# Reworked prologue for the gate and adapter projections, with weight loading, first-block inputs and the adapter's first layer moved into the recurrent loop

A Trainium2 kernel in Tile, reviewed for correctness before it was run.

## The reference

~~~python
import numpy as np
import jax
import jax.numpy as jnp
def _softmax(x, axis=-1):
    return jax.nn.softmax(x, axis=axis)
def _gelu(x):
    return jax.nn.gelu(x, approximate=True)
def _silu(x):
    return jax.nn.silu(x)
def _sigmoid(x):
    return jax.nn.sigmoid(x)
def _layernorm(x, axis=-1, eps=1e-05):
    m = jnp.mean(x, axis=axis, keepdims=True)
    v = jnp.var(x, axis=axis, keepdims=True)
    return (x - m) / jnp.sqrt(v + eps)
def _scatter_add(tgt, idx, src, axis=0):
    return tgt.at[idx].add(src)
def _segment_sum(src, seg, n):
    return jax.ops.segment_sum(src, seg, n)
kernel_name = 'mk_cond_resid_d4_seqx_r2_c4d35f'
def setup_inputs(seed: int=0):
    np.random.seed(seed)
    _w = jnp.asarray
    def _rec_inputs():
        import jax
        import jax.numpy as jnp
        _rk = jax.random.key(seed)
        x = -0.000125 + 0.9999 * jax.random.normal(jax.random.fold_in(_rk, 1), (16, 512, 512), jnp.float32)
        _lenS = 512 - jax.random.randint(jax.random.fold_in(_rk, 7), (16,), 0, max(1, 512 // 4) + 1, jnp.int32)
        _lenS2 = 512 - jax.random.randint(jax.random.fold_in(_rk, 8), (16,), 0, max(1, 512 // 4) + 1, jnp.int32)
        cond_1024 = 0.00782532 + 1.00527 * jax.random.normal(jax.random.fold_in(_rk, 11), (16, 512), jnp.float32)
        return (x, cond_1024)
    x, cond_1024 = _rec_inputs()
    def _L0_cond_setup():
        import jax, jax.numpy as jnp
        import numpy as np
        INV_SQRT2 = 0.7071067811865476
        key = jax.random.key(seed)
        k1, k2, k3, k4 = jax.random.split(key, 4)
        B, N, d = (8, 2048, 512)
        scale = 1.0 / np.sqrt(d)
        return {'v': jax.random.normal(k1, (B, N, d), dtype=jnp.float32), 'q_pool': jax.random.normal(k2, (B, d), dtype=jnp.float32), 'W1': jax.random.normal(k3, (d, d), dtype=jnp.float32) * scale, 'b1': jnp.zeros((d,), dtype=jnp.float32), 'W2': jax.random.normal(k4, (d, d), dtype=jnp.float32) * scale, 'b2': jnp.zeros((d,), dtype=jnp.float32)}
    _L0_cond_all = _L0_cond_setup()
    _L0_cond_in = {k: v for k, v in _L0_cond_all.items() if k in ('W1', 'b1', 'W2', 'b2')}
    del _L0_cond_all
    def _L1_cond_setup():
        import jax, jax.numpy as jnp
        import numpy as np
        import math
        N, T, D, H = (128, 256, 512, 512)
        key = jax.random.key(seed)
        k1, k2, k3, k4 = jax.random.split(key, 4)
        x = jax.random.normal(k1, (N, T, D), dtype=jnp.float32)
        h0 = jax.random.normal(k2, (N, H), dtype=jnp.float32)
        Wx = jax.random.normal(k3, (D, H), dtype=jnp.float32) / math.sqrt(D)
        Wh = jax.random.normal(k4, (H, H), dtype=jnp.float32) / math.sqrt(H)
        b = jnp.zeros((H,), dtype=jnp.float32)
        return {'x': x, 'h0': h0, 'Wx': Wx, 'Wh': Wh, 'b': b}
    _L1_cond_all = _L1_cond_setup()
    _L1_cond_in = {k: v for k, v in _L1_cond_all.items() if k in ('Wx', 'Wh', 'b')}
    del _L1_cond_all
    def _L2_cond_setup():
        import jax, jax.numpy as jnp
        import numpy as np
        EPS = 1e-08
        key = jax.random.key(seed)
        ks = jax.random.split(key, 8)
        B, S, D, H = (8, 1024, 512, 512)
        scale = 1.0 / np.sqrt(D)
        return {'input_seq': jax.random.normal(ks[0], (B, S, D), dtype=jnp.float32), 'initial_hidden': jax.random.normal(ks[1], (B, H), dtype=jnp.float32), 'W_f': jax.random.normal(ks[2], (H, D), dtype=jnp.float32) * scale, 'b_f': jnp.zeros((H,), dtype=jnp.float32), 'W_i': jax.random.normal(ks[3], (H, D), dtype=jnp.float32) * scale, 'b_i': jnp.zeros((H,), dtype=jnp.float32), 'W_h': jax.random.normal(ks[4], (H, D), dtype=jnp.float32) * scale, 'b_h': jnp.zeros((H,), dtype=jnp.float32)}
    _L2_cond_all = _L2_cond_setup()
    _L2_cond_in = {k: v for k, v in _L2_cond_all.items() if k in ('W_f', 'b_f', 'W_i', 'b_i', 'W_h', 'b_h')}
    del _L2_cond_all
    def _L3_cond_setup():
        import jax, jax.numpy as jnp
        import numpy as np
        B, T, D = (128, 32, 512)
        ADA, INTER, RANK = (512, 512, 8)
        LN_EPS = 1e-05
        def _layernorm(x, g, b):
            mu = jnp.mean(x, axis=-1, keepdims=True)
            var = jnp.var(x, axis=-1, keepdims=True)
            return (x - mu) * jax.lax.rsqrt(var + LN_EPS) * g + b
        key = jax.random.key(seed)
        ks = jax.random.split(key, 9)
        return {'x': jax.random.normal(ks[0], (B, T, D), dtype=jnp.float32), 'ada_emb': jax.random.normal(ks[1], (B, ADA), dtype=jnp.float32), 'base_layer': jax.random.normal(ks[2], (D, D), dtype=jnp.float32), 'w1': jax.random.normal(ks[3], (ADA, INTER), dtype=jnp.float32) * 0.02, 'b1': jnp.zeros((INTER,), dtype=jnp.float32), 'w2': jax.random.normal(ks[4], (INTER, 2 * D * RANK), dtype=jnp.float32) * 0.02, 'b2': jnp.zeros((2 * D * RANK,), dtype=jnp.float32), 'ln_g': jnp.ones((ADA,), dtype=jnp.float32), 'ln_b': jnp.zeros((ADA,), dtype=jnp.float32)}
    _L3_cond_all = _L3_cond_setup()
    _L3_cond_in = {k: v for k, v in _L3_cond_all.items() if k in ('base_layer', 'w1', 'b1', 'w2', 'b2', 'ln_g', 'ln_b')}
    del _L3_cond_all
    return {'x': x, 'cond_1024': cond_1024, 'L0_cond_W1': _L0_cond_in['W1'], 'L0_cond_b1': _L0_cond_in['b1'], 'L0_cond_W2': _L0_cond_in['W2'], 'L0_cond_b2': _L0_cond_in['b2'], 'L1_cond_Wx': _L1_cond_in['Wx'], 'L1_cond_Wh': _L1_cond_in['Wh'], 'L1_cond_b': _L1_cond_in['b'], 'L2_cond_W_f': _L2_cond_in['W_f'], 'L2_cond_b_f': _L2_cond_in['b_f'], 'L2_cond_W_i': _L2_cond_in['W_i'], 'L2_cond_b_i': _L2_cond_in['b_i'], 'L2_cond_W_h': _L2_cond_in['W_h'], 'L2_cond_b_h': _L2_cond_in['b_h'], 'L3_cond_base_layer': _L3_cond_in['base_layer'], 'L3_cond_w1': _L3_cond_in['w1'], 'L3_cond_b1': _L3_cond_in['b1'], 'L3_cond_w2': _L3_cond_in['w2'], 'L3_cond_b2': _L3_cond_in['b2'], 'L3_cond_ln_g': _L3_cond_in['ln_g'], 'L3_cond_ln_b': _L3_cond_in['ln_b']}
def reference(x, cond_1024, L0_cond_W1, L0_cond_b1, L0_cond_W2, L0_cond_b2, L1_cond_Wx, L1_cond_Wh, L1_cond_b, L2_cond_W_f, L2_cond_b_f, L2_cond_W_i, L2_cond_b_i, L2_cond_W_h, L2_cond_b_h, L3_cond_base_layer, L3_cond_w1, L3_cond_b1, L3_cond_w2, L3_cond_b2, L3_cond_ln_g, L3_cond_ln_b):
    import jax
    import jax.numpy as jnp
    def _L0_cond_ref(v, q_pool, W1, b1, W2, b2):
        import jax, jax.numpy as jnp
        import numpy as np
        INV_SQRT2 = 0.7071067811865476
        B, N, d = v.shape
        h = jax.nn.silu(q_pool @ W1.T + b1)
        gate = jax.nn.sigmoid(h @ W2.T + b2)[:, None, :]
        levels = int(np.log2(N))
        a = v
        details = []
        for _ in range(levels):
            e, o = (a[:, 0::2], a[:, 1::2])
            details.append((e - o) * INV_SQRT2)
            a = (e + o) * INV_SQRT2
        a = a * gate
        for dc in reversed(details):
            dc = dc * gate
            e = (a + dc) * INV_SQRT2
            o = (a - dc) * INV_SQRT2
            n = e.shape[1]
            a = jnp.stack([e, o], axis=2).reshape(B, 2 * n, d)
        return v + a
    def _L1_cond_ref(x, h0, Wx, Wh, b):
        import jax, jax.numpy as jnp
        import numpy as np
        import math
        N, T, D, H = (128, 256, 512, 512)
        xw = jnp.einsum('ntd,dh->nth', x, Wx) + b
        def step(h_prev, xw_t):
            h_next = jnp.tanh(xw_t + h_prev @ Wh)
            return (h_next, h_next)
        _, hs = jax.lax.scan(step, h0, jnp.swapaxes(xw, 0, 1))
        return jnp.swapaxes(hs, 0, 1)
    def _L2_cond_ref(input_seq, initial_hidden, W_f, b_f, W_i, b_i, W_h, b_h):
        import jax, jax.numpy as jnp
        import numpy as np
        EPS = 1e-08
        forget_gate = jax.nn.sigmoid(jnp.einsum('bsd,hd->bsh', input_seq, W_f) + b_f)
        input_gate = jax.nn.sigmoid(jnp.einsum('bsd,hd->bsh', input_seq, W_i) + b_i)
        gate_sum = forget_gate + input_gate + EPS
        forget_norm = forget_gate / gate_sum
        input_norm = input_gate / gate_sum
        candidate = jnp.einsum('bsd,hd->bsh', input_seq, W_h) + b_h
        new_info = input_norm * candidate
        log_ret = jnp.log(forget_norm + EPS)
        log_cumprod = jnp.cumsum(log_ret, axis=1)
        B, _, H = log_cumprod.shape
        padded = jnp.concatenate([jnp.zeros((B, 1, H), dtype=log_cumprod.dtype), log_cumprod], axis=1)
        scaling = jnp.exp(log_cumprod[:, -1:, :] - padded[:, :-1, :])
        hidden = jnp.cumsum(scaling * new_info, axis=1)
        hidden = hidden + jnp.exp(log_cumprod) * initial_hidden[:, None, :]
        return hidden
    def _L3_cond_ref(x, ada_emb, base_layer, w1, b1, w2, b2, ln_g, ln_b):
        import jax, jax.numpy as jnp
        import numpy as np
        B, T, D = (128, 32, 512)
        ADA, INTER, RANK = (512, 512, 8)
        LN_EPS = 1e-05
        def _layernorm(x, g, b):
            mu = jnp.mean(x, axis=-1, keepdims=True)
            var = jnp.var(x, axis=-1, keepdims=True)
            return (x - mu) * jax.lax.rsqrt(var + LN_EPS) * g + b
        b, t, d = x.shape
        ae = _layernorm(ada_emb, ln_g, ln_b)
        h = jax.nn.gelu(ae @ w1 + b1, approximate=False)
        xw = h @ w2 + b2
        x_a, x_b = jnp.split(xw, 2, axis=-1)
        x_a = x_a.reshape(b, d, RANK)
        x_b = x_b.reshape(b, d, RANK)
        layer = base_layer[None, :, :] + jnp.einsum('bdr,bkr->bdk', x_a, x_b)
        out = jnp.einsum('btc,bco->bto', x, layer)
        return x + out
    x = x + _L0_cond_ref(x, cond_1024, L0_cond_W1, L0_cond_b1, L0_cond_W2, L0_cond_b2)
    x = x + _L1_cond_ref(x, cond_1024, L1_cond_Wx, L1_cond_Wh, L1_cond_b)
    x = x + _L2_cond_ref(x, cond_1024, L2_cond_W_f, L2_cond_b_f, L2_cond_W_i, L2_cond_b_i, L2_cond_W_h, L2_cond_b_h)
    x = x + _L3_cond_ref(x, cond_1024, L3_cond_base_layer, L3_cond_w1, L3_cond_b1, L3_cond_w2, L3_cond_b2, L3_cond_ln_g, L3_cond_ln_b)
    return x
_drawn_inputs = setup_inputs
def setup_inputs(seed=0):
    import zlib
    import numpy as np
    out = dict(_drawn_inputs(seed))
    spreads = {'L0_cond_b1': (0.0, 0.8),
     'L0_cond_b2': (0.0, 0.8),
     'L1_cond_b': (0.0, 0.487),
     'L2_cond_b_f': (0.0, 0.8),
     'L2_cond_b_i': (0.0, 0.8),
     'L2_cond_b_h': (0.0, 0.8),
     'L3_cond_b1': (0.0, 0.507),
     'L3_cond_b2': (0.0, 0.1),
     'L3_cond_ln_g': (1.0, 0.6),
     'L3_cond_ln_b': (0.0, 0.8)}
    factors = {'L2_cond_W_f': 6.925, 'L2_cond_W_i': 7.051, 'L2_cond_W_h': 4.689}
    for name, (base, spread) in spreads.items():
        noise = np.random.default_rng([zlib.crc32(name.encode()), seed]).standard_normal(out[name].shape)
        drawn = base * np.exp(spread * noise) if base else spread * noise
        out[name] = jnp.asarray(drawn.astype(out[name].dtype))
    for name, factor in factors.items():
        out[name] = (out[name] * factor).astype(out[name].dtype)
    return out
~~~

## The kernel before

This version passed the check below.

~~~python
from contextlib import ExitStack
import concourse.bass as bass
import concourse.tile as tile
from concourse import mybir
from concourse.masks import make_identity
from concourse._compat import with_exitstack
F32 = mybir.dt.float32
AF = mybir.ActivationFunctionType
ALU = mybir.AluOpType
P = 128
B, S, D = 16, 512, 512
KC = D // P
R = 8
T = 8
NBLK = S // T
G = T // 2
BP = 2 * B
HP = 3 * B
EPS = 1e-8
LN_EPS = 1e-5
NVEC = 8
(C_L0B1, C_L0B2, C_BF, C_BI, C_BH, C_L3B1, C_LNG, C_LNB) = range(NVEC)
@with_exitstack
def kernel_body(
    ctx: ExitStack,
    tc: tile.TileContext,
    xT: bass.AP,
    cond: bass.AP,
    condT: bass.AP,
    w1T: bass.AP,
    w2T: bass.AP,
    wx: bass.AP,
    wh: bass.AP,
    wfT: bass.AP,
    wiT: bass.AP,
    wcT: bass.AP,
    base: bass.AP,
    l3w1: bass.AP,
    l3w2: bass.AP,
    b2a: bass.AP,
    b2b: bass.AP,
    vecs: bass.AP,
    l1b: bass.AP,
    out: bass.AP,
):
    nc = tc.nc
    PSUM = bass.MemoryType.PSUM
    def chunks(w):
        return w.rearrange("(k p) n -> p k n", p=P)
    def col(which, j):
        return vec_sb[:, which * KC + j : which * KC + j + 1]
    keep = ctx.enter_context(tc.tile_pool(name="keep", bufs=1))
    vec_sb = keep.tile([P, NVEC * KC], F32)
    condT_sb = keep.tile([P, KC, B], F32)
    ident = keep.tile([P, P], F32)
    g2 = keep.tile([P, KC, B], F32)
    hT3 = keep.tile([P, KC, BP], F32)
    b2a_sb = keep.tile([P, P], F32)
    wf_sb = keep.tile([P, KC, D], F32)
    wi_sb = keep.tile([P, KC, D], F32)
    wc_sb = keep.tile([P, KC, D], F32)
    base_sb = keep.tile([P, KC, D], F32)
    dram = ctx.enter_context(tc.tile_pool(name="dram", bufs=1, space=bass.MemoryType.DRAM))
    factor = [dram.tile([B, R, D], F32, name=f"factor_{i}") for i in range(2)]
    rnn = ExitStack()
    rw = rnn.enter_context(tc.tile_pool(name="rw", bufs=1))
    xpool = rnn.enter_context(tc.tile_pool(name="xpool", bufs=3))
    apool = rnn.enter_context(tc.tile_pool(name="apool", bufs=2))
    w2pool = rnn.enter_context(tc.tile_pool(name="w2pool", bufs=1))
    wx_sb = rw.tile([P, KC, D], F32)
    wh_sb = rw.tile([P, KC, D], F32)
    h_even = [rw.tile([P, KC, HP], F32, name=f"h_even_{i}") for i in range(2)]
    h_odd = [rw.tile([P, KC, HP], F32, name=f"h_odd_{i}") for i in range(G)]
    h0 = rw.tile([P, KC, HP], F32)
    nc.gpsimd.memset(hT3, 0.0)
    for h in (h0, *h_even, *h_odd):
        nc.gpsimd.memset(h, 0.0)
    bias_row = rw.tile([P, D], F32)
    ones_row = rw.tile([P, BP], F32)
    nc.gpsimd.memset(bias_row, 0.0)
    nc.gpsimd.memset(ones_row, 0.0)
    nc.gpsimd.memset(ones_row[0:1, :], 1.0)
    nc.scalar.dma_start(
        out=bias_row[0:1, :].rearrange("p (k n) -> p k n", k=KC), in_=l1b.rearrange("(o k) n -> o k n", o=1)
    )
    def load_x(n):
        xb = xpool.tile([P, KC, T, B], F32, tag="xb", name=f"xb_{n}")
        nc.sync.dma_start(
            out=xb.rearrange("p k t b -> p k (t b)"),
            in_=xT[:, n * T : (n + 1) * T, :].rearrange("(k p) t b -> p k (t b)", p=P),
        )
        return xb
    with tc.tile_pool(name="pre", bufs=1, side="right") as pre, tc.tile_pool(
        name="ps_pre", bufs=4, space=PSUM
    ) as ps_pre:
        w1_sb = pre.tile([P, KC, D], F32)
        w2_sb = pre.tile([P, KC, D], F32)
        l3w1_sb = pre.tile([P, KC, D], F32)
        cond_sb = pre.tile([B, D], F32)
        nc.sync.dma_start(out=w1_sb, in_=chunks(w1T))
        nc.scalar.dma_start(out=condT_sb, in_=chunks(condT))
        nc.gpsimd.tensor_copy(h0[:, :, B : 2 * B], condT_sb)
        nc.scalar.dma_start(out=vec_sb, in_=vecs)
        nc.scalar.dma_start(out=w2_sb, in_=chunks(w2T))
        nc.sync.dma_start(out=cond_sb, in_=cond)
        nc.sync.dma_start(out=l3w1_sb, in_=chunks(l3w1))
        xs = [load_x(0), load_x(1)]
        nc.scalar.dma_start(out=wx_sb, in_=chunks(wx))
        nc.sync.dma_start(out=wh_sb, in_=chunks(wh))
        nc.gpsimd.memset(b2a_sb, 0.0)
        for c in range(KC):
            nc.scalar.dma_start(
                out=b2a_sb[c * BP : c * BP + R, :], in_=b2a[:, c, :].rearrange("p r -> r p")
            )
        make_identity(nc, ident)
        def small(w_sb, src, j, name):
            ps = ps_pre.tile([P, B], F32, tag="pre", name=name)
            for k in range(KC):
                nc.tensor.matmul(
                    ps,
                    w_sb[:, k, j * P : (j + 1) * P],
                    src[:, k, :],
                    start=(k == 0),
                    stop=(k == KC - 1),
                )
            return ps
        hq = pre.tile([P, KC, B], F32)
        for j in range(KC):
            ps = small(w1_sb, condT_sb, j, f"hq_{j}")
            nc.scalar.activation(hq[:, j, :], ps, AF.Silu, bias=col(C_L0B1, j))
        gate = pre.tile([P, KC, B], F32)
        for j in range(KC):
            ps = small(w2_sb, hq, j, f"gate_{j}")
            nc.scalar.activation(gate[:, j, :], ps, AF.Sigmoid, bias=col(C_L0B2, j))
        nc.vector.tensor_scalar(g2, gate, 2.0, None, ALU.add)
        stats = pre.tile([B, 6], F32)
        nc.vector.bn_stats(stats, cond_sb)
        mv = pre.tile([B, 2], F32)
        nc.vector.bn_aggr(mv, stats)
        var = pre.tile([B, 1], F32)
        nc.vector.tensor_scalar(var, mv[:, 1:2], LN_EPS, None, ALU.add)
        std = pre.tile([B, 1], F32)
        nc.scalar.activation(std, var, AF.Sqrt)
        rstd = pre.tile([B, 1], F32)
        nc.vector.reciprocal(rstd, std)
        xhat = pre.tile([B, D], F32)
        nc.vector.tensor_scalar(xhat, cond_sb, mv[:, 0:1], rstd, ALU.subtract, ALU.mult)
        aeT = pre.tile([P, KC, B], F32)
        for k in range(KC):
            ps = ps_pre.tile([P, B], F32, tag="pre", name=f"ae_{k}")
            nc.tensor.transpose(ps, xhat[:, k * P : (k + 1) * P], ident[:B, :B])
            nc.vector.tensor_scalar(
                aeT[:, k, :], ps, col(C_LNG, k), col(C_LNB, k), ALU.mult, ALU.add
            )
        for j in range(KC):
            ps = small(l3w1_sb, aeT, j, f"h3_{j}")
            nc.scalar.activation(hT3[:, j, :B], ps, AF.Gelu, bias=col(C_L3B1, j))
    x2pool = ctx.enter_context(tc.tile_pool(name="x2pool", bufs=1, side="right"))
    x2 = x2pool.tile([P, KC, B, S], F32)
    ps_r = rnn.enter_context(tc.tile_pool(name="ps_r", bufs=2, space=PSUM))
    ps_p = rnn.enter_context(tc.tile_pool(name="ps_p", bufs=1, space=PSUM))
    def load_factor(i):
        which, r = divmod(i, R)
        w = [w2pool.tile([P, D], F32, tag="w2", name=f"w2_{i}_{k}", bufs=6) for k in range(KC)]
        for k in range(KC):
            nc.sync.dma_start(out=w[k], in_=l3w2[which, r, k * P : (k + 1) * P, :])
        bias = None
        if which:
            bias = w2pool.tile([P, P], F32, tag="b2b", name=f"b2b_{i}")
            for j in range(KC):
                nc.sync.dma_start(
                    out=bias[j * BP : (j + 1) * BP, :],
                    in_=b2b[r : r + 1, j * P : (j + 1) * P].to_broadcast([BP, P]),
                )
        return w, bias, ps_p.tile([P, P], F32, tag="pf", name=f"pf_{i}")
    def factor_part(loaded, k):
        w, _, ps = loaded
        for j in range(KC):
            nc.tensor.matmul(
                ps[j * BP : (j + 1) * BP, :],
                hT3[:, k, :],
                w[k][:, j * P : (j + 1) * P],
                start=(k == 0),
                stop=(k == KC - 1),
                skip_group_check=True,
            )
    def store_factor(i, loaded):
        which, r = divmod(i, R)
        _, bias, ps = loaded
        got = w2pool.tile([P, P], F32, tag="got", name=f"got_{i}")
        if which:
            nc.vector.tensor_tensor(got, ps, bias, ALU.add)
        else:
            nc.vector.tensor_copy(got, ps)
        for j in range(KC):
            nc.sync.dma_start(
                out=factor[which][:, r, j * P : (j + 1) * P], in_=got[j * BP : j * BP + B, :]
            )
    def gated(xb):
        nc.gpsimd.tensor_tensor(
            xb, xb, g2.unsqueeze(2).to_broadcast([P, KC, T, B]), ALU.mult
        )
    for xb in xs:
        gated(xb)
    def tile_columns(w, j):
        return w.rearrange("p (c q f) -> p q c f", c=KC, f=BP)[:, j]
    def accumulate(pre, g, j, lhsT, w, start=False):
        nc.tensor.matmul(
            pre[j * BP : (j + 1) * BP, g, :],
            lhsT,
            tile_columns(w, j),
            start=start,
            stop=False,
            skip_group_check=True,
        )
    def inputs(n, i, pre):
        g, k = divmod(i, KC)
        for j in range(KC):
            if k == 0:
                accumulate(pre, g, j, ones_row, bias_row, start=(g == 0))
        for j in range(KC):
            accumulate(
                pre, g, j, xs[n][:, k, 2 * g : 2 * g + 2, :].rearrange("p t b -> p (t b)"), wx_sb[:, k, :]
            )
    def fresh(n):
        return ps_r.tile([P, G, P], F32, tag="pre", name=f"pre_{n}")
    pre = fresh(0)
    for i in range(G * KC):
        inputs(0, i, pre)
    h_prev = h0[:, :, B:]
    for n in range(NBLK):
        if n + 1 < NBLK:
            nxt = fresh(n + 1)
        if n + 2 < NBLK:
            xs.append(load_x(n + 2))
            gated(xs[n + 2])
        loaded = load_factor(n - 1) if 1 <= n <= 2 * R else None
        for s in range(T):
            g, odd = divmod(s, 2)
            for k in range(KC):
                for j in range(KC):
                    accumulate(pre, g, j, h_prev[:, k, :], wh_sb[:, k, :])
            if n + 1 < NBLK:
                inputs(n + 1, 2 * s, nxt)
                inputs(n + 1, 2 * s + 1, nxt)
            if loaded and s >= KC:
                factor_part(loaded, s - KC)
            a = apool.tile([P, P], F32, tag="a", name=f"a_{n}_{s}")
            nc.scalar.activation(a, pre[:, g, :], AF.Tanh)
            if odd:
                h = h_odd[g]
                turned, h_prev = h[:, :, :BP], h[:, :, B:]
            else:
                h = h_even[g % 2]
                turned, h_prev = h[:, :, B:], h[:, :, :BP]
            nc.vector.transpose(turned, a.rearrange("p (c f) -> p c f", c=KC))
            if odd:
                at = slice(n * T + 2 * g, n * T + 2 * g + 2)
                nc.gpsimd.tensor_tensor(
                    x2[:, :, :, at].rearrange("p k b t -> p k t b"),
                    xs[n][:, :, 2 * g : 2 * g + 2, :],
                    turned.rearrange("p k (t b) -> p k t b", t=2),
                    ALU.add,
                )
        if loaded:
            store_factor(n - 1, loaded)
        if n == 2:
            nc.sync.dma_start(out=wf_sb, in_=chunks(wfT))
            nc.sync.dma_start(out=wi_sb, in_=chunks(wiT))
            nc.sync.dma_start(out=wc_sb, in_=chunks(wcT))
            nc.sync.dma_start(out=base_sb, in_=chunks(base))
            for k in range(KC):
                diag = base_sb[:, k, k * P : (k + 1) * P]
                nc.vector.scalar_tensor_tensor(diag, ident, 2.0, diag, ALU.mult, ALU.add)
        pre = nxt
    rnn.close()
    x3pool = ctx.enter_context(tc.tile_pool(name="x3pool", bufs=2))
    work = ctx.enter_context(tc.tile_pool(name="work", bufs=2))
    zero = work.tile([P, 1], F32, bufs=1)
    nc.gpsimd.memset(zero, 0.0)
    zeros = zero.to_broadcast([P, S])
    layer = work.tile([P, KC, D], F32, bufs=1)
    ps_g = ctx.enter_context(tc.tile_pool(name="ps_g", bufs=1, space=PSUM))
    ps_o = ctx.enter_context(tc.tile_pool(name="ps_o", bufs=2, space=PSUM))
    def gate_unit(b, j, x3):
        ps = []
        for w_sb, tag, bufs in ((wf_sb, "pf", 1), (wi_sb, "pi", 1), (wc_sb, "pc", 2)):
            p = ps_g.tile([P, S], F32, tag=tag, name=f"{tag}_{b}_{j}", bufs=bufs)
            for k in range(KC):
                nc.tensor.matmul(
                    p,
                    w_sb[:, k, j * P : (j + 1) * P],
                    x2[:, k, b, :],
                    start=(k == 0),
                    stop=(k == KC - 1),
                )
            ps.append(p)
        pf, pi, pc = ps
        f = work.tile([P, S], F32, tag="f", name=f"f_{b}_{j}")
        i = work.tile([P, S], F32, tag="i", name=f"i_{b}_{j}")
        s = work.tile([P, S], F32, tag="s", name=f"s_{b}_{j}")
        nc.scalar.activation(f, pf, AF.Sigmoid, bias=col(C_BF, j))
        nc.scalar.activation(i, pi, AF.Sigmoid, bias=col(C_BI, j))
        nc.vector.scalar_tensor_tensor(s, f, EPS, i, ALU.add, ALU.add)
        nc.vector.reciprocal(s, s)
        nc.vector.tensor_tensor(f, f, s, ALU.mult)
        nc.vector.tensor_scalar(f, f, EPS, None, ALU.add)
        nc.vector.tensor_tensor(i, i, s, ALU.mult)
        nc.vector.scalar_tensor_tensor(i, pc, col(C_BH, j), i, ALU.add, ALU.mult)
        nc.vector.tensor_tensor_scan(
            s[:, ::-1], f[:, ::-1], zeros, 1.0, ALU.mult, ALU.add
        )
        nc.vector.tensor_tensor(i, i, s, ALU.mult)
        nc.vector.tensor_tensor_scan(s, i, zeros, 0.0, ALU.add, ALU.add)
        nc.vector.tensor_tensor_scan(
            f, f, zeros, condT_sb[:, j, b : b + 1], ALU.mult, ALU.add
        )
        nc.gpsimd.tensor_tensor(s, s, f, ALU.add)
        nc.gpsimd.tensor_tensor(x3[:, j, :], s, x2[:, j, b, :], ALU.add)
    def load_layer(b):
        at = work.tile([P, P], F32, tag="at", name=f"at_{b}")
        bt = work.tile([P, D], F32, tag="bt", name=f"bt_{b}")
        for c in range(KC):
            rows = slice(c * BP, c * BP + R)
            nc.sync.dma_start(out=at[rows, :], in_=factor[0][b, :, c * P : (c + 1) * P])
            nc.sync.dma_start(out=bt[rows, :], in_=factor[1][b])
        for c in range(KC):
            rows = slice(c * BP, c * BP + R)
            nc.gpsimd.tensor_tensor(at[rows, :], at[rows, :], b2a_sb[rows, :], ALU.add)
        return at, bt
    def make_layer(b, at, bt, cs):
        for c in cs:
            pl = ps_g.tile([P, D], F32, tag="pl", name=f"pl_{b}_{c}", bufs=2)
            rows = slice(c * BP, c * BP + R)
            nc.tensor.matmul(pl, at[rows, :], bt[rows, :], start=True, stop=True)
            nc.vector.tensor_tensor(layer[:, c, :], pl, base_sb[:, c, :], ALU.add)
    def last_layer(b, x3):
        for t in range(S // P):
            at = slice(t * P, (t + 1) * P)
            po = ps_o.tile([P, D], F32, tag="po", name=f"po_{b}_{t}")
            for k in range(KC):
                nc.tensor.matmul(
                    po, x3[:, k, at], layer[:, k, :], start=(k == 0), stop=(k == KC - 1)
                )
            osb = work.tile([P, D], F32, tag="osb", name=f"osb_{b}_{t}")
            nc.scalar.copy(osb, po)
            nc.sync.dma_start(out=out[b, at, :], in_=osb)
    pending = None
    for b in range(B):
        x3 = x3pool.tile([P, KC, S], F32, tag="x3", name=f"x3_{b}")
        at, bt = load_layer(b)
        for j in range(KC):
            gate_unit(b, j, x3)
            if j == 1 and pending is not None:
                last_layer(*pending)
            if j >= 2:
                make_layer(b, at, bt, (2 * j - 4, 2 * j - 3))
        pending = (b, x3)
    last_layer(*pending)
def kernel(**inputs):
    import numpy as _np
    import concourse.bacc as _bacc
    import concourse.tile as _tile
    from concourse import mybir as _mybir
    from concourse.bass_utils import run_bass_kernel_spmd as _run
    a = {k: _np.asarray(v) for k, v in inputs.items()}
    def columns(v):
        return v.reshape(KC, P).T
    vecs = [
        "L0_cond_b1", "L0_cond_b2", "L2_cond_b_f", "L2_cond_b_i", "L2_cond_b_h",
        "L3_cond_b1", "L3_cond_ln_g", "L3_cond_ln_b",
    ]
    b2 = a["L3_cond_b2"].reshape(2, D, R)
    laid = {
        "xT": a["x"].transpose(2, 1, 0),
        "cond": a["cond_1024"],
        "condT": a["cond_1024"].T,
        "w1T": a["L0_cond_W1"].T,
        "w2T": a["L0_cond_W2"].T,
        "wx": a["L1_cond_Wx"],
        "wh": a["L1_cond_Wh"],
        "wfT": a["L2_cond_W_f"].T,
        "wiT": a["L2_cond_W_i"].T,
        "wcT": a["L2_cond_W_h"].T,
        "base": a["L3_cond_base_layer"],
        "l3w1": a["L3_cond_w1"],
        "l3w2": a["L3_cond_w2"].reshape(D, 2, D, R).transpose(1, 3, 0, 2),
        "b2a": b2[0].reshape(KC, P, R).transpose(1, 0, 2),
        "b2b": b2[1].T,
        "vecs": _np.concatenate([columns(a[v]) for v in vecs], axis=1),
        "l1b": a["L1_cond_b"].reshape(KC, P),
    }
    nc = _bacc.Bacc("TRN2", target_bir_lowering=False, num_devices=1)
    arrays, args = {}, []
    for name, v in laid.items():
        v = _np.ascontiguousarray(v)
        arrays[f"in_{name}_dram"] = v
        args.append(
            nc.dram_tensor(
                f"in_{name}_dram", v.shape, _mybir.dt.from_np(v.dtype), kind="ExternalInput"
            ).ap()
        )
    args.append(
        nc.dram_tensor("out_0_dram", (B, S, D), _mybir.dt.float32, kind="ExternalOutput").ap()
    )
    with _tile.TileContext(nc) as tc:
        kernel_body(tc, *args)
    r = _run(nc, [arrays], core_ids=[0])
    return r.results[0]["out_0_dram"]
~~~

## The change

The change shortens the time before the recurrent loop starts. The two gate layers now use their input (the conditioning vector, then `hq`) as the stationary operand, 32 columns wide, and place the output in four PSUM quadrants. A 32x32 vector transpose then turns the result back to feature-major, and Silu is formed as z times its sigmoid. The adapter's first layer, most of block 0's input projections and the `b2a` loads move into loop trips where there is room, and the startup DMAs are reordered by when they are needed.

~~~diff
--- before.py
+++ after.py
@@ -71,10 +71,13 @@
     wh_sb = rw.tile([P, KC, D], F32)
     h_even = [rw.tile([P, KC, HP], F32, name=f"h_even_{i}") for i in range(2)]
     h_odd = [rw.tile([P, KC, HP], F32, name=f"h_odd_{i}") for i in range(G)]
     h0 = rw.tile([P, KC, HP], F32)
+    aeT = rw.tile([P, KC, BP], F32)
+    nc.gpsimd.memset(h0, 0.0)
+    nc.gpsimd.memset(aeT, 0.0)
     nc.gpsimd.memset(hT3, 0.0)
-    for h in (h0, *h_even, *h_odd):
+    for h in (*h_even, *h_odd):
         nc.gpsimd.memset(h, 0.0)
     bias_row = rw.tile([P, D], F32)
     ones_row = rw.tile([P, BP], F32)
     nc.gpsimd.memset(bias_row, 0.0)
@@ -89,51 +92,29 @@
             out=xb.rearrange("p k t b -> p k (t b)"),
             in_=xT[:, n * T : (n + 1) * T, :].rearrange("(k p) t b -> p k (t b)", p=P),
         )
         return xb
+    def tile_columns(w, j):
+        return w.rearrange("p (c q f) -> p q c f", c=KC, f=BP)[:, j]
+    def vector_of(which):
+        return vec_sb[:, which * KC : (which + 1) * KC].unsqueeze(2).to_broadcast([P, KC, BP])
     with tc.tile_pool(name="pre", bufs=1, side="right") as pre, tc.tile_pool(
-        name="ps_pre", bufs=4, space=PSUM
+        name="ps_pre", bufs=2, space=PSUM
     ) as ps_pre:
         w1_sb = pre.tile([P, KC, D], F32)
         w2_sb = pre.tile([P, KC, D], F32)
-        l3w1_sb = pre.tile([P, KC, D], F32)
         cond_sb = pre.tile([B, D], F32)
+        nc.sync.dma_start(out=condT_sb, in_=chunks(condT))
+        nc.gpsimd.tensor_copy(h0[:, :, B : 2 * B], condT_sb)
+        nc.sync.dma_start(out=cond_sb, in_=cond)
+        nc.sync.dma_start(out=vec_sb, in_=vecs)
         nc.sync.dma_start(out=w1_sb, in_=chunks(w1T))
-        nc.scalar.dma_start(out=condT_sb, in_=chunks(condT))
-        nc.gpsimd.tensor_copy(h0[:, :, B : 2 * B], condT_sb)
-        nc.scalar.dma_start(out=vec_sb, in_=vecs)
-        nc.scalar.dma_start(out=w2_sb, in_=chunks(w2T))
-        nc.sync.dma_start(out=cond_sb, in_=cond)
-        nc.sync.dma_start(out=l3w1_sb, in_=chunks(l3w1))
-        xs = [load_x(0), load_x(1)]
-        nc.scalar.dma_start(out=wx_sb, in_=chunks(wx))
+        nc.sync.dma_start(out=w2_sb, in_=chunks(w2T))
+        xs = [load_x(0)]
+        nc.sync.dma_start(out=wx_sb, in_=chunks(wx))
         nc.sync.dma_start(out=wh_sb, in_=chunks(wh))
-        nc.gpsimd.memset(b2a_sb, 0.0)
-        for c in range(KC):
-            nc.scalar.dma_start(
-                out=b2a_sb[c * BP : c * BP + R, :], in_=b2a[:, c, :].rearrange("p r -> r p")
-            )
+        xs.append(load_x(1))
         make_identity(nc, ident)
-        def small(w_sb, src, j, name):
-            ps = ps_pre.tile([P, B], F32, tag="pre", name=name)
-            for k in range(KC):
-                nc.tensor.matmul(
-                    ps,
-                    w_sb[:, k, j * P : (j + 1) * P],
-                    src[:, k, :],
-                    start=(k == 0),
-                    stop=(k == KC - 1),
-                )
-            return ps
-        hq = pre.tile([P, KC, B], F32)
-        for j in range(KC):
-            ps = small(w1_sb, condT_sb, j, f"hq_{j}")
-            nc.scalar.activation(hq[:, j, :], ps, AF.Silu, bias=col(C_L0B1, j))
-        gate = pre.tile([P, KC, B], F32)
-        for j in range(KC):
-            ps = small(w2_sb, hq, j, f"gate_{j}")
-            nc.scalar.activation(gate[:, j, :], ps, AF.Sigmoid, bias=col(C_L0B2, j))
-        nc.vector.tensor_scalar(g2, gate, 2.0, None, ALU.add)
         stats = pre.tile([B, 6], F32)
         nc.vector.bn_stats(stats, cond_sb)
         mv = pre.tile([B, 2], F32)
         nc.vector.bn_aggr(mv, stats)
@@ -144,27 +125,56 @@
         rstd = pre.tile([B, 1], F32)
         nc.vector.reciprocal(rstd, std)
         xhat = pre.tile([B, D], F32)
         nc.vector.tensor_scalar(xhat, cond_sb, mv[:, 0:1], rstd, ALU.subtract, ALU.mult)
-        aeT = pre.tile([P, KC, B], F32)
         for k in range(KC):
-            ps = ps_pre.tile([P, B], F32, tag="pre", name=f"ae_{k}")
+            ps = ps_pre.tile([P, B], F32, tag="ae", name=f"ae_{k}")
             nc.tensor.transpose(ps, xhat[:, k * P : (k + 1) * P], ident[:B, :B])
             nc.vector.tensor_scalar(
-                aeT[:, k, :], ps, col(C_LNG, k), col(C_LNB, k), ALU.mult, ALU.add
+                aeT[:, k, :B], ps, col(C_LNG, k), col(C_LNB, k), ALU.mult, ALU.add
             )
-        for j in range(KC):
-            ps = small(l3w1_sb, aeT, j, f"h3_{j}")
-            nc.scalar.activation(hT3[:, j, :B], ps, AF.Gelu, bias=col(C_L3B1, j))
+        def turned_layer(src, w_sb, which, name):
+            ps = ps_pre.tile([P, P], F32, tag="pre", name=f"ps_{name}")
+            for k in range(KC):
+                for j in range(KC):
+                    nc.tensor.matmul(
+                        ps[j * BP : (j + 1) * BP, :],
+                        src(k),
+                        tile_columns(w_sb[:, k, :], j),
+                        start=(k == 0),
+                        stop=(k == KC - 1),
+                        skip_group_check=True,
+                    )
+            z = pre.tile([P, KC, BP], F32, name=name)
+            nc.vector.transpose(z, ps.rearrange("p (c f) -> p c f", c=KC))
+            nc.vector.tensor_tensor(z, z, vector_of(which), ALU.add)
+            gate = pre.tile([P, KC, BP], F32, name=f"gate_{name}")
+            nc.scalar.activation(gate, z, AF.Sigmoid)
+            return z, gate
+        z, gate = turned_layer(lambda k: h0[:, k, B:], w1_sb, C_L0B1, "hq")
+        hq = pre.tile([P, KC, BP], F32)
+        nc.vector.tensor_tensor(hq, z, gate, ALU.mult)
+        _, gate = turned_layer(lambda k: hq[:, k, :], w2_sb, C_L0B2, "g")
+        nc.vector.tensor_scalar(g2, gate[:, :, :B], 2.0, None, ALU.add)
     x2pool = ctx.enter_context(tc.tile_pool(name="x2pool", bufs=1, side="right"))
     x2 = x2pool.tile([P, KC, B, S], F32)
     ps_r = rnn.enter_context(tc.tile_pool(name="ps_r", bufs=2, space=PSUM))
     ps_p = rnn.enter_context(tc.tile_pool(name="ps_p", bufs=1, space=PSUM))
+    def load_chunks(w, name):
+        tiles = [w2pool.tile([P, D], F32, tag="w2", name=f"{name}_{k}", bufs=6) for k in range(KC)]
+        for k in range(KC):
+            nc.sync.dma_start(out=tiles[k], in_=w[k * P : (k + 1) * P, :])
+        return tiles
+    def load_first():
+        return load_chunks(l3w1, "l3w1"), None, ps_p.tile([P, P], F32, tag="pf", name="ph3")
+    def finish_first(loaded):
+        z = w2pool.tile([P, KC, BP], F32, tag="got", name="h3")
+        nc.vector.transpose(z, loaded[2].rearrange("p (c f) -> p c f", c=KC))
+        for c in range(KC):
+            nc.scalar.activation(hT3[:, c, :B], z[:, c, :B], AF.Gelu, bias=col(C_L3B1, c))
     def load_factor(i):
         which, r = divmod(i, R)
-        w = [w2pool.tile([P, D], F32, tag="w2", name=f"w2_{i}_{k}", bufs=6) for k in range(KC)]
-        for k in range(KC):
-            nc.sync.dma_start(out=w[k], in_=l3w2[which, r, k * P : (k + 1) * P, :])
+        w = load_chunks(l3w2[which, r], f"w2_{i}")
         bias = None
         if which:
             bias = w2pool.tile([P, P], F32, tag="b2b", name=f"b2b_{i}")
             for j in range(KC):
@@ -172,15 +182,15 @@
                     out=bias[j * BP : (j + 1) * BP, :],
                     in_=b2b[r : r + 1, j * P : (j + 1) * P].to_broadcast([BP, P]),
                 )
         return w, bias, ps_p.tile([P, P], F32, tag="pf", name=f"pf_{i}")
-    def factor_part(loaded, k):
+    def factor_part(loaded, k, columns, src):
         w, _, ps = loaded
         for j in range(KC):
             nc.tensor.matmul(
                 ps[j * BP : (j + 1) * BP, :],
-                hT3[:, k, :],
-                w[k][:, j * P : (j + 1) * P],
+                src[:, k, :],
+                columns(w[k], j),
                 start=(k == 0),
                 stop=(k == KC - 1),
                 skip_group_check=True,
             )
@@ -199,12 +209,14 @@
     def gated(xb):
         nc.gpsimd.tensor_tensor(
             xb, xb, g2.unsqueeze(2).to_broadcast([P, KC, T, B]), ALU.mult
         )
-    for xb in xs:
-        gated(xb)
-    def tile_columns(w, j):
-        return w.rearrange("p (c q f) -> p q c f", c=KC, f=BP)[:, j]
+    def straight(w, j):
+        return w[:, j * P : (j + 1) * P]
+    nc.vector.tensor_tensor(
+        xs[0], xs[0], g2.unsqueeze(2).to_broadcast([P, KC, T, B]), ALU.mult
+    )
+    gated(xs[1])
     def accumulate(pre, g, j, lhsT, w, start=False):
         nc.tensor.matmul(
             pre[j * BP : (j + 1) * BP, g, :],
             lhsT,
@@ -224,28 +236,33 @@
             )
     def fresh(n):
         return ps_r.tile([P, G, P], F32, tag="pre", name=f"pre_{n}")
     pre = fresh(0)
-    for i in range(G * KC):
+    for i in range(KC):
         inputs(0, i, pre)
     h_prev = h0[:, :, B:]
     for n in range(NBLK):
         if n + 1 < NBLK:
             nxt = fresh(n + 1)
         if n + 2 < NBLK:
             xs.append(load_x(n + 2))
             gated(xs[n + 2])
-        loaded = load_factor(n - 1) if 1 <= n <= 2 * R else None
+        loaded = load_first() if n == 0 else load_factor(n - 1) if n <= 2 * R else None
         for s in range(T):
             g, odd = divmod(s, 2)
             for k in range(KC):
                 for j in range(KC):
                     accumulate(pre, g, j, h_prev[:, k, :], wh_sb[:, k, :])
+            if n == 0 and s < T - 2:
+                inputs(0, KC + 2 * s, pre)
+                inputs(0, KC + 2 * s + 1, pre)
             if n + 1 < NBLK:
                 inputs(n + 1, 2 * s, nxt)
                 inputs(n + 1, 2 * s + 1, nxt)
-            if loaded and s >= KC:
-                factor_part(loaded, s - KC)
+            if loaded and n == 0 and s < KC:
+                factor_part(loaded, s, tile_columns, aeT)
+            if loaded and n and s >= KC:
+                factor_part(loaded, s - KC, straight, hT3)
             a = apool.tile([P, P], F32, tag="a", name=f"a_{n}_{s}")
             nc.scalar.activation(a, pre[:, g, :], AF.Tanh)
             if odd:
                 h = h_odd[g]
@@ -261,10 +278,19 @@
                     xs[n][:, :, 2 * g : 2 * g + 2, :],
                     turned.rearrange("p k (t b) -> p k t b", t=2),
                     ALU.add,
                 )
-        if loaded:
+        if n == 0:
+            finish_first(loaded)
+        elif loaded:
             store_factor(n - 1, loaded)
+        if n == 2 * R + 1:
+            nc.gpsimd.memset(b2a_sb, 0.0)
+        if 0 <= n - 2 * R - 1 < KC:
+            c = n - 2 * R - 1
+            nc.sync.dma_start(
+                out=b2a_sb[c * BP : c * BP + R, :], in_=b2a[:, c, :].rearrange("p r -> r p")
+            )
         if n == 2:
             nc.sync.dma_start(out=wf_sb, in_=chunks(wfT))
             nc.sync.dma_start(out=wi_sb, in_=chunks(wiT))
             nc.sync.dma_start(out=wc_sb, in_=chunks(wcT))
~~~

## The check

The check is the build for the chip, then a run in the instruction-level simulator with its race detector on. The run must end, and the outputs must be finite and agree with the reference within bounds. The ways it can end:

A. it passes
B. a data race: two accesses to the same memory (SBUF, PSUM or DRAM) that nothing orders, a PSUM bank conflict among them
C. a semaphore race: a wait that different increments can meet, or an increment or clear that is not ordered with a wait and can change what the wait sees
D. deadlock or hang: instructions wait on each other for ever, whether the build finds the cycle, the simulator stops, or the run times out
E. NaN or inf turns up in an output or on the way
F. wrong values: finite, but they differ from the reference by more than the check allows
G. a read of memory that was never written or still holds another tile's data, or an access out of bounds
H. the build refuses the kernel: no space, an operand or instruction that the hardware rules do not allow, or a check of the builder such as low-precision accumulation
I. the chip stops the program with an error

## The review, before the run

**Prologue tiles in `pre` (bufs=1).** This is the riskiest area, because tiles of one tag share the pool's slots.
- A tile with neither tag nor name takes its variable's name as tag.
- An explicit name must act as the tag too. `h_even_0` and `h_even_1` live together in a bufs=1 pool of the version that passed.
- `turned_layer` allocates `z = pre.tile([P, KC, BP], F32, name=name)`, and its first call passes `"hq"`. That tile therefore has tag `hq`.
- The caller then writes `hq = pre.tile([P, KC, BP], F32)`, whose inferred tag is also `hq`. Two tiles now want one slot.
- The first write of the second tile is `nc.vector.tensor_tensor(hq, z, gate, ALU.mult)`, which also reads the first tile.
- The slot is freed only after every accessor of `z` has run, and this multiply is one of them. The multiply needs the slot and the slot needs the multiply. No reordering breaks that cycle, so the build should report it.
- The other names (`g`, `gate_hq`, `gate_g`) are distinct, as are `w1_sb`, `cond_sb`, `xhat` and the rest.

**Layout of `turned_layer`.** Safe. Row j·32+b, column c·32+f holds feature c·128+j·32+f. The blockwise transpose gives z[j·32+f, c, b], which matches `vec_sb` and the chunked weights.

**Accumulation bits.** Safe. `start=(k == 0)` runs once per quadrant j. By the Trainium skill's PSUM page, a starting matmul clears one bank on only the quadrants it writes, so the four groups do not disturb each other.

**PSUM space.** Safe. `ps_pre` holds tags `ae` and `pre` at two banks each, four in all. Later `ps_r` takes two and `ps_p` one.

**Vector transpose from PSUM.** This is new, since earlier transposes read SBUF. The data are fp32 in whole 32x32 blocks and the skill lists VectorE as a PSUM reader. A builder refusal is a small risk.

**Block 0 inputs.** Safe.
- `range(KC)` covers g=0. Steps 0–1 add i=4..7, steps 2–3 add 8..11, and steps 4–5 add 12..15. Each g is complete before step 2g.
- The bias matmul for g>0 has no start flag and meets bits cleared by g=0, so it overwrites.
- These matmuls share a bank with the tanh reads, but Tile orders same-bank accesses of one tensor.

**Adapter's first layer.** Safe.
- `aeT` is zeroed to 32 columns, filled in `:B`, and read at n=0, s=0..3.
- `finish_first` reads `ph3` before `pf_0` takes the single `pf` slot at n=1, s=4.
- `hT3` is written before `factor_part` reads it at n=1, and its upper columns stay zero.

**`w2` slots.** Safe. Six slots serve four `l3w1` tiles and then four tiles per factor, released as the matmuls finish.

**`b2a_sb`.** Safe. The memset comes at n=17 and the DMAs at n=17..20, all before `load_layer`.

**SBUF.** Tight but fitting. `keep` 34944, `rw` 24448, `xpool` 6144, `apool` 1024, `w2pool` 13312 and `x2` 131072 bytes sum to 210944 per partition, against about 212992 usable. The change adds 512 bytes for `aeT`.

**Uninitialised reads.** None found. `h0` is zeroed, then its columns 16..31 are filled, and `h0[:, k, B:]` is fully defined.

**Numerics.** z·sigmoid(z) is Silu, and `gate[:, :, :B]` plus 2 is the factor used before. `xs[0]` takes the same product on VectorE as it took on GpSimd.

**Least trusted place:** the tag `hq` shared by the tile inside `turned_layer` and the caller's product tile.

A 0.19, B 0.01, C 0.01, D 0.70, E 0.01, F 0.02, G 0.02, H 0.04, I 0.00

Forecast: D.

## The result

The version deadlocked.

~~~text
DeadlockException: Deadlock detected!
Tile hq_180 (needed by I-181, InstTensorTensor from kernel.py::155) is waiting for a slot of tag 'hq' (without tag= or offset=, a tile's tag is its name) of pool 'pre' (bufs=1); all of that tag's slots are held by hq_175.
Tile xb_3_572 (needed by I-573, InstDMACopy from kernel.py::91) is waiting for a slot of tag 'xb' of pool 'xpool' (bufs=3); all of that tag's slots are held by xb_0_124, xb_1_128, xb_2_241.
Tile w2_0_2_577 (needed by I-581, InstDMACopy from kernel.py::165) is waiting for a slot of tag 'w2' of pool 'w2pool' (bufs=6); all of that tag's slots are held by l3w1_0_244, l3w1_1_245, l3w1_2_246, l3w1_3_247, w2_0_0_575, w2_0_1_576.
Tile b2b_9_3035 (needed by I-3036, InstDMACopy from kernel.py::181) is waiting for a slot of tag 'b2b' of pool 'w2pool' (bufs=1); all of that tag's slots are held by b2b_8_2759.
If the tiles on a line above must be live at the same time, raise bufs= for their tag or give some of them another tag.
  line 432, in kernel: with _tile.TileContext(nc) as tc:
~~~

## The repair

A later version passed the same check. Against the failing version:

~~~diff
--- before.py
+++ after.py
@@ -144,7 +144,7 @@
                         stop=(k == KC - 1),
                         skip_group_check=True,
                     )
-            z = pre.tile([P, KC, BP], F32, name=name)
+            z = pre.tile([P, KC, BP], F32, name=f"z_{name}")
             nc.vector.transpose(z, ps.rearrange("p (c f) -> p c f", c=KC))
             nc.vector.tensor_tensor(z, z, vector_of(which), ALU.add)
             gate = pre.tile([P, KC, BP], F32, name=f"gate_{name}")
~~~

## Why

**The fault.** Two tiles of the pool `pre` (bufs=1) share one tag while both must be live in one instruction. In code order:

1. The first call is `turned_layer(lambda k: h0[:, k, B:], w1_sb, C_L0B1, "hq")`. Inside it, `z = pre.tile([P, KC, BP], F32, name=name)` makes a tile named `hq`. There is no `tag=`, so its tag is its name, as the tool says: "without tag= or offset=, a tile's tag is its name". This is `hq_175`, the holder. Its first write is `nc.vector.transpose(z, ...)`, then the bias add in place, and the Sigmoid reads it.
2. The function returns that tile, and the caller writes `hq = pre.tile([P, KC, BP], F32)`. With neither name nor tag it takes the variable's name, again `hq`. This is `hq_180`, the waiter.
3. Its first write is `nc.vector.tensor_tensor(hq, z, gate, ALU.mult)`, the `InstTensorTensor` I-181 of the message.

The later tile waits for the earlier one. I-181 cannot start until `hq_180` has a slot. The tag's only slot belongs to `hq_175` until all of its accessors are done, and I-181 is one of them because it reads `z`. The cycle lies within a single instruction, so no reordering opens it.

**The other lines of the message.**
- `xb_3_572` waits for three earlier tiles, `xb_0_124`, `xb_1_128` and `xb_2_241`. Each is multiplied by `g2`, and `g2` comes from the second `turned_layer` call, which reads `hq`. None of the three can finish.
- `b2b_9_3035` waits for the earlier `b2b_8_2759`, which is read in `store_factor` together with `pf_8`; the matmuls into `pf_8` need `w2_8` tiles, which come after the stuck `w2_0_2` in the tag `w2`.
- `w2_0_2_577` finds all six slots taken by the four earlier `l3w1` tiles and `w2_0_0`, `w2_0_1`. The two `w2_0` tiles are read at block 1, by matmuls that need `hT3`, which the `l3w1` matmuls feed.

**The repair.** It has one line: `name=name` becomes `name=f"z_{name}"`. The inner tiles now have the tags `z_hq` and `z_g`, and the tag `hq` belongs to the caller's tile alone. Source and destination of the multiply each have a slot. This is a cure, because the two tiles really were live together and now have separate memory. It costs one more slot, KC × BP × 4 = 512 bytes per partition, in a pool that closes before the loop.

The repair leaves `xpool`, `w2pool` and their `bufs` untouched, and the repaired version passed. The other three tile lines of the message were therefore consequences. The passing run also clears, as far as this check goes, the rest of the change: the vector transpose from PSUM, the moved block-0 inputs, the adapter's first layer in the loop and the late `b2a_sb` loads.

Multiplying in place into `z`, without a second tile, should also remove the cycle (not run).

**Not settled.** The `l3w1` matmuls read `aeT`, which does not depend on `hq`. The message does not show which dependency or scheduling order kept those four tiles held, and the `w2` and `b2b` lines hang on them.

## On a chip

No program reaches a chip: the exception is raised at `with _tile.TileContext(nc) as tc:`, before `_run` is called, so the harm is that the kernel cannot be built. This rests on the tool message and the order of lines in `kernel`; no run shows the two tiles sharing bytes without the wait.

## The review in hindsight

The review was right in letter and cause. The deciding step was reading the name argument as a slot tag and following the string "hq" from the call into `turned_layer`, then setting it beside the caller's variable `hq`. It supported the tag rule from code that had already passed: `h_even_0` and `h_even_1` are live together in a bufs=1 pool, which works only if the name separates their slots. The tool message states the same rule.

The second deciding step was asking whether the waiting instruction is itself an accessor of the holder. A shared tag alone need not deadlock: the later tile may merely wait. The multiply reads `z` and first writes `hq`, so the wait can never end.

The places it closed as safe (PSUM banks, accumulation bits, the block-0 schedule, SBUF bytes) are borne out by the repaired version, which leaves them as they were except for 512 bytes more in `pre`, a pool that the review's SBUF sum does not include. No real flaw shows.

## What to carry to other kernels

When a helper allocates tiles under a name passed in as a string, list the resulting tags beside those the caller gets from its variable names in the same pool. In an SBUF or PSUM pool with bufs=1 and no `bufs=` on the tiles themselves, two tiles of one tag deadlock if one instruction reads the older and makes the first write to the newer. In a report with several waiting tiles, look first for a waiter whose own instruction reads the holder: here that line was the cause, and a repair that touched only it removed the others.
